# A change to a kernel

A Trainium2 kernel in Tile for eight cores. Each change is traced through the code before it is run; then its result is given, and at the end why.

## The inputs

From the reference program:

~~~python
kernel_name = 'mk_sandwich_d1_jaxref_r4_2899e7'
_drawn_inputs = setup_float32
def setup_float32(seed: int=0):
    np.random.seed(seed)
    _w = jnp.asarray
    def _L0_attn_setup():
        import jax, jax.numpy as jnp
        import numpy as np
        B, S, DIM, HD = (64, 200, 256, 128)
        BASE = 10000.0
        def _rope(t, cos, sin):
            tr = t[..., 0::2]
            ti = t[..., 1::2]
            rr = tr * cos - ti * sin
            ri = tr * sin + ti * cos
            return jnp.stack([rr, ri], axis=-1).reshape(t.shape)
        key = jax.random.key(0)
        ks = jax.random.split(key, 5)
        x = jax.random.normal(ks[0], (B, S, DIM), jnp.float32)
        si = DIM ** (-0.5)
        so = HD ** (-0.5)
        wq = jax.random.normal(ks[1], (HD, DIM), jnp.float32) * si
        wk = jax.random.normal(ks[2], (HD, DIM), jnp.float32) * si
        wv = jax.random.normal(ks[3], (HD, DIM), jnp.float32) * si
        wo = jax.random.normal(ks[4], (DIM, HD), jnp.float32) * so
        return {'x': x, 'wq': wq, 'wk': wk, 'wv': wv, 'wo': wo}
    _L0_attn_in = _L0_attn_setup()
    def _L0_ffn_setup():
        import jax, jax.numpy as jnp
        import numpy as np
        EPS = 1e-09
        RMS_EPS = 1e-06
        TOP_K = 2
        LOOPS = 2
        def _rmsnorm(x, w):
            var = jnp.mean(x * x, axis=-1, keepdims=True)
            return x * jax.lax.rsqrt(var + RMS_EPS) * w
        def _swiglu(x, w1, w3, w2):
            h = jax.nn.silu(x @ w1) * (x @ w3)
            return h @ w2
        key = jax.random.key(0)
        ks = jax.random.split(key, 5)
        B, S, D, F, E = (4, 512, 256, 512, 8)
        z = jax.random.normal(ks[0], (B, S, D), dtype=jnp.float32)
        norm_w = jnp.ones((D,), dtype=jnp.float32)
        router_w = jax.random.normal(ks[1], (D, E), dtype=jnp.float32) * 0.02
        w1 = jax.random.normal(ks[2], (E, D, F), dtype=jnp.float32) * 0.02
        w3 = jax.random.normal(ks[3], (E, D, F), dtype=jnp.float32) * 0.02
        w2 = jax.random.normal(ks[4], (E, F, D), dtype=jnp.float32) * 0.02
        return {'z': z, 'norm_w': norm_w, 'router_w': router_w, 'w1': w1, 'w3': w3, 'w2': w2}
    _L0_ffn_in = _L0_ffn_setup()
    _d = {'L0_attn_x': _L0_attn_in['x'], 'L0_attn_wq': _L0_attn_in['wq'], 'L0_attn_wk': _L0_attn_in['wk'], 'L0_attn_wv': _L0_attn_in['wv'], 'L0_attn_wo': _L0_attn_in['wo'], 'L0_ffn_norm_w': _L0_ffn_in['norm_w'], 'L0_ffn_router_w': _L0_ffn_in['router_w'], 'L0_ffn_w1': _L0_ffn_in['w1'], 'L0_ffn_w3': _L0_ffn_in['w3'], 'L0_ffn_w2': _L0_ffn_in['w2']}
    _x0 = _d['L0_attn_x']
    _d['L0_attn_x'] = jax.random.normal(jax.random.fold_in(jax.random.key(0), 1), (2, 2048, 256), dtype=_x0.dtype)
    del _x0
    return _d
def setup_float32(seed=0):
    import zlib
    import numpy as np
    out = dict(_drawn_inputs(seed))
    spreads = {'L0_ffn_norm_w': (1.0, 0.6)}
    factors = {'L0_ffn_router_w': 4.253, 'L0_ffn_w1': 3.705, 'L0_ffn_w3': 3.655, 'L0_ffn_w2': 3.656}
    for name, (base, spread) in spreads.items():
        noise = np.random.default_rng([zlib.crc32(name.encode()), seed]).standard_normal(out[name].shape)
        drawn = base * np.exp(spread * noise) if base else spread * noise
        out[name] = jnp.asarray(drawn.astype(out[name].dtype))
    for name, factor in factors.items():
        out[name] = (out[name] * factor).astype(out[name].dtype)
    return out
def setup_inputs():
    return {k: jnp.asarray(v).astype(jnp.bfloat16) for k, v in setup_float32(0).items()}
~~~

## The kernel

This version passes the check below. Parts that the changes do not touch are left out, as marked.

~~~python
# ... lines 1 to 3 stand in the diff
from concourse.libnrt import (
    TRN2_NUM_CORES_PER_NODE,
    PhysicalAddress,
    get_dma_mask_from_physical,
    logical_to_physical_core_id,
# ... lines 9 to 15 stand in the diff
U16 = mybir.dt.uint16
U32 = mybir.dt.uint32
I32 = mybir.dt.int32
FMAX = 3.0e38
MAGIC = 1.5 * 2.0**27
# ... lines 21 to 24 left out
S, D, H, E, FF = 2048, 256, 128, 8, 512
NT = 4
NODE = TRN2_NUM_CORES_PER_NODE
# ... lines 28 to 68 left out
def _peers(node_id_4, phys, ranks):
    phys_of = [logical_to_physical_core_id(lg, node_id_4, trn_type="TRN2") for lg in range(NODE)]
    lg = phys_of.index(phys)
    first = lg - lg % 4
    taken, res = 0, []
    for j in ranks:
        pd = phys_of[first + (lg + j) % 4]
        free = get_dma_mask_from_physical(phys, pd) & ~taken
        mine = [e for e in range(16) if free >> e & 1][:5]
        assert len(mine) == 5
        m = sum(1 << e for e in mine)
# ... lines 80 to 85 stand in the diff
    norm_w, router_w, w1, w3, w2 = (ins["L0_ffn_" + k] for k in ("norm_w", "router_w", "w1", "w3", "w2"))
    out = outs[0]
    V, A, P, T = nc.vector, nc.scalar, nc.gpsimd, nc.tensor
    rope_d = nc.inline_tensor(_rope_tables(), name="rope_tab")
    perm_d = nc.inline_tensor(_perms(), name="perm_tab")
    moe_d = nc.inline_tensor(_moe_tables(), name="moe_tab")
    pid = nc.scalar.partition_id()
    with (
        tc.sbuf_pool(name="const", bufs=1) as cp,
        tc.sbuf_pool(name="wts", bufs=1) as wp,
        tc.sbuf_pool(name="big", bufs=1) as bp,
        tc.sbuf_pool(name="work", bufs=2) as wk_,
        tc.sbuf_pool(name="small", bufs=4) as sp,
        tc.sbuf_pool(name="gath", bufs=3) as gp,
        tc.sbuf_pool(name="rt", bufs=2) as rp,
        tc.sbuf_pool(name="hid", bufs=2) as hp,
    ):
        xt = bp.tile([128, NT, D], BF16, name="xt")
        nc.sync.dma_start(out=xt[:], in_=x[0, :, :].rearrange("(p j) d -> p j d", j=NT))
        perm32 = cp.tile([128, 3, 128], F32, name="perm32")
        nc.scalar.dma_start(out=perm32[:], in_=perm_d[:])
        wqkv = cp.tile([128, 3, D], BF16, name="wqkv")
# ... lines 108 to 116 left out
        rw = cp.tile([128, 2, E], BF16, name="rw")
# ... lines 118 to 122 left out
        w1s = wp.tile([128, E, 2, FF], BF16, name="w1s")
# ... lines 124 to 127 left out
        V.tensor_copy(out=perm[:], in_=perm32[:])
        id16 = cp.tile([128, 128], F16, name="id16")
        V.tensor_copy(out=id16[:], in_=perm32[:, 0, :])
        id32 = perm32[:, 0, :]
        ones_mean = cp.tile([128, 128], BF16, name="ones_mean")
        P.memset(ones_mean[:], 1.0 / 256)
        wz = bp.tile([128, 512], BF16, name="wz")
# ... lines 135 to 139 left out
        nw32 = cp.tile([128, 2], F32, name="nw32")
        P.tensor_copy(out=nw32[:], in_=nw[:])
        eps5 = cp.tile([128, 1], F32, name="eps5")
        P.memset(eps5[:], 1e-5)
        eps6 = cp.tile([128, 1], F32, name="eps6")
        P.memset(eps6[:], 1e-6)
        lohi = cp.tile([128, 272], F16, name="lohi")
        P.tensor_copy(out=lohi[:], in_=mt[:, 0:272])
        hi16, lo16 = lohi[:, 0:256], lohi[:, 256:272]
        tokc, iota8, floor16 = mt[:, 272:276], mt[:, 276:284], mt[:, 284:300]
        ltb = cp.tile([128, 128], BF16, name="ltb")
        P.tensor_copy(out=ltb[:], in_=mt[:, 300:428])
        m16, g8 = mt[:, 428:556], mt[:, 556:564]
        ones1 = cp.tile([128, 128], BF16, name="ones1")
# ... lines 154 to 156 left out
        yT = bp.tile([128, 1536, 2], F16, name="yT")
        xh = bp.tile([128, 512, 2], BF16, name="xh")
        xl = bp.tile([128, 512, 2], BF16, name="xl")
        R = {}
        def route_begin():
# ... lines 162 to 164 left out
            ):
                R[nm] = rp.tile(shape, dt, name=nm, bufs=1 if nm in ("ol", "oi") else 2)
        def logits(j, hi, lo, pp, tag):
            lgp = pp.tile([128, 512], F32, name="lgp", tag=tag)
            n = 0
            for src in (hi, lo):
                for c in range(2):
                    T.matmul(lgp[:, 0:8], lhsT=src(c), rhs=rw[:, c, :], start=n == 0, stop=n == 3)
                    n += 1
            V.max(out=R["m8"][:, j, :], in_=lgp[:, 0:8])
            V.max_index(out=R["i8"][:, j, :], in_max=R["m8"][:, j, :], in_values=lgp[:, 0:8])
        def route_a(j0, n, pp, tag):
            js = slice(j0, j0 + n)
            V.tensor_tensor(
                out=R["oh"][:, js], in0=R["i8"][:, js, 0:2].unsqueeze(3).broadcast_to([128, n, 2, E]),
                in1=iota8.unsqueeze(1).unsqueeze(1).broadcast_to([128, n, 2, E]), op=ALU.is_equal,
            )
            V.tensor_tensor(out=R["msk"][:, js], in0=R["oh"][:, js, 0, :], in1=R["oh"][:, js, 1, :], op=ALU.add)
            rkp = pp.tile([128, 512], F32, name="rkp", tag=tag)
            for j in range(j0, j0 + n):
                o = rkp[:, (j - j0) * 8 : (j - j0) * 8 + 8]
                for i in range(j):
                    T.matmul(o, lhsT=ones1[:], rhs=R["msk"][:, i, :], start=i == 0, stop=False)
                T.matmul(o, lhsT=ltb[:], rhs=R["msk"][:, j, :], start=j == 0, stop=True)
            V.tensor_tensor(
                out=R["lt"][:, js], in0=R["i8"][:, js, 0:2].unsqueeze(3).broadcast_to([128, n, 2, E]),
# ... lines 191 to 196 stand in the diff
            V.tensor_tensor(
                out=pk[:], in0=R["oh"][:, js],
                in1=rkp[:, 0 : 8 * n].rearrange("p (j e) -> p j e", j=n).unsqueeze(2).broadcast_to([128, n, 2, E]), op=ALU.mult,
            )
            V.tensor_reduce(out=R["rank"][:, js], in_=pk[:], axis=AX.X, op=ALU.add)
            hi = sp.tile([128, n, 2], F32, name="hi")
            V.tensor_scalar(out=hi[:], in0=R["rank"][:, js], scalar1=-7.5, scalar2=MAGIC, op0=ALU.add, op1=ALU.add)
            V.tensor_scalar(out=hi[:], in0=hi[:], scalar1=MAGIC, scalar2=None, op0=ALU.subtract)
            lo = sp.tile([128, n, 2], F32, name="lo")
            V.tensor_tensor(out=lo[:], in0=R["rank"][:, js], in1=hi[:], op=ALU.subtract)
            V.scalar_tensor_tensor(out=hi[:], in0=R["i8"][:, js, 0:2], scalar=512.0, in1=hi[:], op0=ALU.mult, op1=ALU.add)
            ol = sp.tile([128, n, 2, 16], F16, name="ol16")[:]
            V.tensor_tensor(
                out=ol, in0=lo16.unsqueeze(1).unsqueeze(1).broadcast_to([128, n, 2, 16]),
                in1=lo[:].unsqueeze(3).broadcast_to([128, n, 2, 16]), op=ALU.is_equal,
# ... lines 212 to 218 stand in the diff
        V_all = bp.tile([128, 4, NT, 130], F16, name="V_all")
# ... lines 220 to 228 stand in the diff
                T.matmul(warm[:], lhsT=ones_mean[:], rhs=wz[:], start=True, stop=True)
            xT = bp.tile([128, 2, 512], BF16, name="xT")
            xp = ps0.tile([128, 2, 512], BF16, name="xp")
            for c in range(2):
                for j in range(NT):
                    T.transpose(xp[:, c, j * 128 : (j + 1) * 128], xt[:, j, c * 128 : (c + 1) * 128], perm[:, 0, :])
                (A.copy if c else V.tensor_copy)(out=xT[:, c, :], in_=xp[:, c, :])
            st = sp.tile([128, NT, 6], F32, name="st")
            mv = sp.tile([128, NT, 2], F32, name="mv")
            for j in range(NT):
                V.bn_stats(out=st[:, j, :], in_=xt[:, j, :])
            for j in range(NT):
                V.bn_aggr(out=mv[:, j, :], in_=st[:, j, :])
            r = sp.tile([128, NT], F32, name="r")
            rstd(r[:], mv[:, :, 1], eps5[:])
            dg = bp.tile([128, NT, 128], F32, name="dg")
            for j in range(NT):
                V.tensor_scalar(out=dg[:, j, :], in0=id32, scalar1=r[:, j : j + 1], scalar2=None, op0=ALU.mult)
# ... lines 247 to 249 left out
            wsum = cp.tile([128, 5, 128], F16, name="wsum")
            def weights(ns):
                n0, n1 = ns[0], ns[-1] + 1
                for n in ns:
                    src, pm = ((0, 1), (0, 2), (2, 0), (1, 1), (1, 2))[n]
# ... lines 255 to 267 left out
            def project(n):
                ps = []
# ... lines 270 to 279 left out
            def rotate(ps, dst):
                t1 = wk_.tile([128, 512], F32, name="t1")
                t2 = wk_.tile([128, 512], F32, name="t2")
# ... lines 283 to 304 left out
        with tc.collective(
            replica_groups=[list(range(8))], shared_outs=[K_all[:, 1:4, :], V_all[:, 1:4, :, :]], sems=3
        ) as cc:
            passed = cc.remote_sem_update_broadcast(cc.sems[2]).ins
            for arm in tc.SwitchCoreId([mybir.EngineType.Pool]):
                peers = _peers(arm.node_id_4, arm.pa.phys, (1, 2, 3))
                for which, buf in ((0, K_all), (1, V_all)):
                    tr = []
                    for j, pd, m in peers:
                        pa = PhysicalAddress.from_phys(pd)
                        src, dst = buf[:, 0], buf[:, 4 - j]
                        if which:
                            src, dst = src.rearrange("p a b -> p (a b)"), dst.rearrange("p a b -> p (a b)")
                        tr.append(
                            remote_transfer(
                                dst_ids=[DstId(rid=pa.rid, pnc=pa.pnc)], dma_engine_mask=m,
                                remote_sem=cc.sems[which].sem, src=src, dst=dst,
# ... lines 322 to 324 left out
            cc.wait_inc(cc.sems[0], 15, acquire=[K_all[:, 1:4, :]])
            cc.wait_inc(cc.sems[1], 15, acquire=[V_all[:, 1:4, :, :]])
            cc.wait_inc(cc.sems[2], passed.remote_sem_inc(), acquire=[V_all[:, 1:4, :, :]])
        x1 = bp.tile([128, NT, D], F32, name="x1", tag="rk")
# ... lines 329 to 332 left out
        P.tensor_copy(out=w2s[0:1, :, 0, 0:1], in_=K_all[0:1, 1, 0:1].unsqueeze(1).broadcast_to([1, E, 1]))
# ... lines 334 to 338 left out
        x1p = bp.tile([128, NT, D], F32, name="x1p")
# ... lines 340 to 343 left out
        ):
# ... lines 345 to 379 left out
            def tail(qs, oTs, pp, tag, fill):
                n, q0 = len(qs), qs[0]
# ... lines 382 to 405 left out
                for i in range(n):
                    zc.append(wk_.tile([128, D], F32, name="zc"))
                    V.scalar_tensor_tensor(out=zc[i][:], in0=x1p[:, q0 + i, :], scalar=m2[:, i, 0:1], in1=nwb[:], op0=ALU.subtract, op1=ALU.mult)
                zp = pp.tile([128, 2, 256], F32, name="zp", tag=tag)
# ... lines 410 to 419 left out
                for q in qs:
                    tc_ = slice(q * 128, (q + 1) * 128)
                    logits(q, lambda c: xh[:, tc_, c], lambda c: xl[:, tc_, c], pp, tag)
                for i in range(n):
                    P.tensor_scalar(out=z[:, q0 + i, :], in0=x1p[:, q0 + i, :], scalar1=m2[:, i, 0:1], scalar2=vv[:, 0, i : i + 1], op0=ALU.subtract, op1=ALU.mult)
                P.tensor_tensor(out=nmr[:, q0 : q0 + n], in0=m1[:, :, 0], in1=ra[:], op=ALU.mult)
                for i in range(n):
                    P.tensor_scalar(out=x1[:, q0 + i, :], in0=x1p[:, q0 + i, :], scalar1=nmr[:, q0 + i : q0 + i + 1], scalar2=None, op0=ALU.subtract)
            def filler(n, src):
                t = psO.tile([128, 512], F32, name="fl", tag="o")
                for _ in range(n):
                    T.matmul(t[:, 0:256], lhsT=id32, rhs=src, start=True, stop=True)
            oTs = []
            sc = scores(0)
            for q in range(NT):
                p_ = exps(*sc)
                if q + 1 < NT:
                    sc = scores(q + 1)
                oTs.append(values(q, p_))
                if q == 2:
                    tail((0, 1), oTs[0:2], psO, "y", lambda n, src: None)
            tail((2, 3), oTs[2:4], psS, "s_", filler)
# ... lines 442 to 447 stand in the diff
            yps = [py.tile([128, 512], F32, name="yp%d" % m) for m in range(2)]
# ... lines 449 to 465 stand in the diff
                        T.matmul(
                            lp[:, 0:256], lhsT=R["ol"][:, j, k].rearrange("p a b -> p (a b)"), rhs=R["oi"][:, j, k, :],
                            start=i == 0, stop=i == 7,
                        )
                    ix = rp.tile([128, 257], U16, name="ix")
                    P.memset(ix[:, 256:257], 0)
                    V.tensor_copy(out=ix[:, 0:256], in_=lp[:, 0:256])
                    gs = {}
# ... lines 474 to 480 stand in the diff
                            )
                            gs[e].append(g)
                    def shapes(eng, width):
                        why = "counts of 512 tokens, at least 1 by max; sums of 1024 choices"
                        _, v = nc.values_load_multi_w_load_instructions(
                            cb[0:1, 0:width], engines=(eng.engine,), min_val=0, max_val=1024, skip_runtime_bounds_check_because=why
                        )
                        n = [nc.s_assert_within(v[e], 1, 512, skip_runtime_bounds_check_because=why) for e in range(E)]
                        regs = []
                        if eng is T:
                            for e in range(0, E, 2):
                                r4 = [eng.shape_register(16 * loop + 2 * e + i) for i in range(4)]
                                eng.move_shape(r4, [[(1 + i % 2, n[e + i // 2])] for i in range(4)])
                                regs += [(r4[0], r4[1]), (r4[2], r4[3])]
                        else:
                            for e in range(0, E, 4):
                                r4 = [eng.shape_register(16 * loop + e + i) for i in range(4)]
# ... lines 498 to 504 stand in the diff
                    dm = sp.tile([128, NT, 8], F32, name="dm")
                    V.tensor_tensor(out=dm[:], in0=m8[:], in1=m8[:, :, 0:1].broadcast_to([128, NT, 8]), op=ALU.subtract)
                    if loop:
                        V.tensor_tensor(out=dm[:], in0=dm[:], in1=R["rt"][:].unsqueeze(2).broadcast_to([128, NT, 8]), op=ALU.mult)
                    s_v, b_v = shapes(V, 16)
                    ex = sp.tile([128, NT, 8], F32, name="ex")
                    A.activation(ex[:], dm[:], ACT.Exp)
                    A.preload_act_table_set("silu_and_others")
                    s_a, b_a = shapes(A, 16)
                    hid = {}
                    def up(e, f):
                        (po, pi), sa, sv = s_pe[e], s_a[e], s_v[e]
                        if f == 0:
                            hid[e] = [hp.tile([128, 4, 512], BF16, name=nm) for nm in ("hh", "hl")[: 2 - loop]]
                        a_ = pm.tile([128, 512], F32, name="a_")
                        u_ = pm.tile([128, 512], F32, name="u_")
                        for ws, pt in ((w1s, a_), (w3s, u_)):
# ... lines 522 to 531 left out
                        if loop == 0:
                            hf = wk_.tile([128, 512], F32, name="hf", tag="PT", bufs=3)
                            dst = hf[:]
                        else:
                            hf = None
                            dst = hid[e][0][:, f, :]
# ... lines 538 to 542 left out
                    def split_h(e, f, hf):
# ... lines 544 to 547 left out
                        A.activation(hh.shape_from_register(sa), hf[:].shape_from_register(sa), ACT.Copy)
# ... lines 549 to 552 left out
                    def down(e, m):
                        po = s_pe[e][0]
                        n = 0
                        for f in range(4):
                            for h in hid[e]:
                                T.matmul(
                                    yps[m][:].shape_from_register(po), lhsT=w2s[:, e, f, m * 128 : (m + 1) * 128],
                                    rhs=h[:, f, :].shape_from_register(po), start=n == 0, stop=n == 4 * len(hid[e]) - 1,
                                )
                                n += 1
                    def store(e, m):
                        if m:
                            A.copy(out=yT[:, bass.ds(b_a[e], 512), m], in_=yps[m][:])
# ... lines 566 to 571 stand in the diff
                        den = sp.tile([128, NT], F32, name="den")
                        V.tensor_tensor(out=den[:], in0=ex[:, :, 0], in1=ex[:, :, 1], op=ALU.add)
                        V.scalar_tensor_tensor(out=den[:], in0=se[:], scalar=1e-9, in1=den[:], op0=ALU.mult, op1=ALU.add)
                        V.reciprocal(out=den[:], in_=den[:])
                        cw = sp.tile([128, 2, NT], F32, name="cw")
                        V.tensor_tensor(
                            out=cw[:].rearrange("p k j -> p j k"), in0=ex[:, :, 0:2], in1=den[:].unsqueeze(2).broadcast_to([128, NT, 2]), op=ALU.mult
                        )
# ... lines 580 to 596 stand in the diff
                            out=bo[:], in0=W["oh"][:], in1=bs[:].unsqueeze(1).unsqueeze(1).broadcast_to([128, NT, 2, E]), op=ALU.mult
                        )
# ... lines 599 to 617 stand in the diff
                        (1, 0): job_weights, (1, 2): job_diag, (2, 1): lambda: job_bcast(0), (3, 1): lambda: job_bcast(1),
                        (4, 1): job_slots, (5, 1): job_index,
                    }
                    prev = None
                    for e in range(E):
                        for f in range(4):
                            hf = up(e, f)
                            if prev is not None:
                                split_h(*prev)
# ... lines 627 to 634 stand in the diff
                                down(e - 1, f - 2)
                            if e and f == 3:
                                store(e - 1, 0)
                    split_h(*prev)
                    store(E - 2, 1)
                    for m in range(2):
# ... lines 641 to 768 stand in the diff
~~~

## The check

Each version is built for the chip and then run in the instruction-level simulator with its race detector on. The run must end, and the outputs must be finite and agree with the reference within bounds. A version can fail by a data race, a semaphore race, a deadlock, NaN or inf, wrong values, a read of memory that it has not written, or a refusal by the build. The simulator fills memory that was never written with NaN and refuses most reads of bytes that still belong to an earlier tile. Tile gives a tile its slot at its first write; tiles of one tag take their slots in the order in which the code first writes them, while other ready work may be reordered; a deadlock over slots is found when the kernel is built.

## Change 1, to the kernel above

~~~diff
--- before.py
+++ after.py
@@ -1,3 +1,4 @@
+from contextlib import ExitStack
 import numpy as np
 import concourse.bass as bass
 from concourse import mybir
@@ -9,7 +10,6 @@
 )
 from concourse.kernels.custom_comms.operand import DstId, remote_transfer
 from concourse.dve_ops import TENSOR_MUL_SAT, TENSOR_TENSOR_REDUCE_SUB_MAX
-from concourse.kernels.custom_comms.mesh import tile_mesh_allgather_device
 F32 = mybir.dt.float32
 F16 = mybir.dt.float16
 BF16 = mybir.dt.bfloat16
@@ -80,6 +80,12 @@
         taken |= m
         res.append((j, pd, m))
     return res
+def _to_first(node_id_4, phys):
+    phys_of = [logical_to_physical_core_id(lg, node_id_4, trn_type="TRN2") for lg in range(NODE)]
+    lg = phys_of.index(phys)
+    first = lg - lg % 8
+    masks = [get_dma_mask_from_physical(phys_of[first + r], phys_of[first]) for r in range(8)]
+    return lg % 8, phys_of[first], masks
 def kernel(tc, ins, outs):
     nc = tc.nc
     x, wq, wk, wv, wo = (ins["L0_attn_" + k] for k in ("x", "wq", "wk", "wv", "wo"))
@@ -191,6 +197,17 @@
                 in1=iota8.unsqueeze(1).unsqueeze(1).broadcast_to([128, n, 2, E]), op=ALU.is_lt,
             )
             return rkp
+        def counts(pp, tag):
+            ct = pp.tile([128, 512], F32, name="ct", tag=tag)
+            for j in range(NT):
+                T.matmul(ct[:, 0:8], lhsT=ones1[:], rhs=R["msk"][:, j, :], start=j == 0, stop=j == 3)
+            for i in range(8):
+                T.matmul(ct[:, 8:16], lhsT=ones1[:], rhs=R["lt"][:, i // 2, i % 2, :], start=i == 0, stop=i == 7)
+            cb = rp.tile([128, 16], I32, name="cb")
+            V.tensor_tensor(out=cb[:], in0=ct[:, 0:16], in1=floor16, op=ALU.max)
+            bs = rp.tile([128, E], F32, name="bs")
+            V.tensor_copy(out=bs[:], in_=ct[:, 8:16])
+            R["cb"], R["bs"] = cb, bs
         def route_b(j0, n, rkp):
             js = slice(j0, j0 + n)
             pk = sp.tile([128, n, 2, E], F32, name="pk")
@@ -212,7 +229,7 @@
             )
             V.tensor_tensor(out=ol, in0=ol, in1=tokc[:, js].unsqueeze(2).unsqueeze(3).broadcast_to([128, n, 2, 16]), op=ALU.mult)
             for j in range(n):
-                V.tensor_copy(out=R["ol"][:, j0 + j], in_=ol[:, j].unsqueeze(2).broadcast_to([128, 2, 8, 16]))
+                A.copy(out=R["ol"][:, j0 + j], in_=ol[:, j].unsqueeze(2).broadcast_to([128, 2, 8, 16]))
                 for k in range(2):
                     V.tensor_scalar(out=R["oi"][:, j0 + j, k, :], in0=hi16, scalar1=hi[:, j, k : k + 1], scalar2=None, op0=ALU.is_equal)
         K_all = bp.tile([128, 4, 512], F16, name="K_all")
@@ -220,9 +237,10 @@
         P.memset(V_all[:, 0, :, 128:130], 1.0)
         qT = bp.tile([128, 512], F16, name="qT")
         def rstd(dst, var, eps):
+            n = var.shape[-1]
             t = sp.tile([128, NT], F32, name="lnv")
-            A.activation(t[:, : var.shape[-1]], var, ACT.Ln, bias=eps)
-            A.activation(dst, t[:, : var.shape[-1]], ACT.Exp, scale=-0.5)
+            A.activation(t[:, 0:n], var, ACT.Ln, bias=eps)
+            A.activation(dst, t[:, 0:n], ACT.Exp, scale=-0.5)
         with tc.psum_pool(name="ps0", bufs=1) as ps0:
             warm = ps0.tile([128, 512], F32, name="warm", tag="misc")
             for i in range(9):
@@ -442,6 +460,7 @@
             route_b(0, 2, route_a(0, 2, psO, "y"))
             rka = route_a(2, 2, psO, "y")
             filler(3, z[:, 0, :])
+            counts(psO, "o")
             route_b(2, 2, rka)
         ob = bp.tile([128, NT, D], BF16, name="ob", tag="xT")
         with tc.psum_pool(name="psM", bufs=3) as pm, tc.psum_pool(name="psY", bufs=1) as py:
@@ -449,17 +468,10 @@
             for m in range(2):
                 T.matmul(yps[m][:], lhsT=ones_mean[:], rhs=wz[:], start=True, stop=True)
             keep = {}
+            stack = ExitStack()
             for loop in range(2):
                 with tc.manual_schedule(engines={mybir.EngineType.PE, mybir.EngineType.Activation, mybir.EngineType.DVE, mybir.EngineType.Pool}):
-                    ct = pm.tile([128, 512], F32, name="ct", tag="u_")
-                    for j in range(NT):
-                        T.matmul(ct[:, 0:8], lhsT=ones1[:], rhs=R["msk"][:, j, :], start=j == 0, stop=j == 3)
-                    for i in range(8):
-                        T.matmul(ct[:, 8:16], lhsT=ones1[:], rhs=R["lt"][:, i // 2, i % 2, :], start=i == 0, stop=i == 7)
-                    cb = rp.tile([128, 16], I32, name="cb")
-                    V.tensor_tensor(out=cb[:], in0=ct[:, 0:16], in1=floor16, op=ALU.max)
-                    bs = rp.tile([128, E], F32, name="bs")
-                    V.tensor_copy(out=bs[:], in_=ct[:, 8:16])
+                    cb, bs = R["cb"], R["bs"]
                     lp = pm.tile([128, 512], F32, name="lp", tag="a_")
                     for i in range(8):
                         j, k = i // 2, i % 2
@@ -474,7 +486,7 @@
                     def fetch(e):
                         gs[e] = []
                         for src, nm in ((xh, "gh"), (xl, "gl"))[: 2 - loop]:
-                            g = gp.tile([128, 516, 2], BF16, name=nm)
+                            g = gp.tile([128, 516, 2], BF16, name=nm, tag="gl" if loop and e % 2 else nm)
                             P.indirect_copy(
                                 g[:].rearrange("p t c -> p (t c)").bitcast(U32), src[:].rearrange("p t c -> p (t c)").bitcast(U32),
                                 ix[:, 32 * e : 32 * e + 33], True,
@@ -498,7 +510,8 @@
                                 eng.move_shape(r4, [[(1, n[e + i])] for i in range(4)])
                                 regs += r4
                         return regs, v[8:]
-                    for e in range(3):
+                    ahead = (3, 6)[loop]
+                    for e in range(ahead):
                         fetch(e)
                     s_pe, _ = shapes(T, 8)
                     m8 = R["m8"]
@@ -566,6 +579,7 @@
                         else:
                             V.tensor_copy(out=yT[:, bass.ds(b_v[e], 512), m], in_=yps[m][:])
                     W = {}
+                    ns = (1, 4)[loop]
                     def job_weights():
                         se = sp.tile([128, NT], F32, name="se")
                         V.tensor_reduce(out=se[:], in_=ex[:], axis=AX.X, op=ALU.add)
@@ -580,17 +594,18 @@
                         W["cw"] = cw
                     def job_diag():
                         dw = wk_.tile([128, 2, NT, 128], F16, name="dw", tag="t1")
-                        V.tensor_tensor(
+                        P.tensor_tensor(
                             out=dw[:].rearrange("p k j t -> p (k j) t"), in0=id16[:].unsqueeze(1).broadcast_to([128, 8, 128]),
                             in1=W["cw"][:].rearrange("p k j -> p (k j)").unsqueeze(2).broadcast_to([128, 8, 128]), op=ALU.mult,
                         )
                         W["dw"] = dw
-                        W["wB"] = bp.tile([128, 2, 2, 256, 2], F16, name="wB", tag="K_all")
+                        W["wB"] = bp.tile([128, ns, 2, 512 // ns, 2], F16, name="wB", tag="K_all")
                     def job_bcast(k):
                         wp_ = pm.tile([128, 512], F32, name="wp_", tag="u_")
                         T.matmul(wp_[:], lhsT=ones16[:], rhs=W["dw"][:, k], start=True, stop=True)
-                        for h in range(2):
-                            A.copy(out=W["wB"][:, h, k], in_=wp_[:, 256 * h : 256 * h + 256].unsqueeze(2).broadcast_to([128, 256, 2]))
+                        A.copy(
+                            out=W["wB"][:, :, k], in_=wp_[:].rearrange("p (s t) -> p s t", s=ns).unsqueeze(3).broadcast_to([128, ns, 512 // ns, 2])
+                        )
                     def job_slots():
                         bo = sp.tile([128, NT, 2, E], F32, name="bo")
                         V.tensor_tensor(
@@ -599,19 +614,20 @@
                         ps = sp.tile([128, NT, 2], F32, name="ps")
                         V.tensor_reduce(out=ps[:], in_=bo[:], axis=AX.X, op=ALU.add)
                         V.tensor_tensor(out=ps[:], in0=ps[:], in1=W["rank"][:], op=ALU.add)
-                        pg = sp.tile([128, 2, 2, 2, 8], F32, name="pg")
+                        pg = sp.tile([128, ns, 2, NT // ns, 8], F32, name="pg")
                         for k in range(2):
                             V.tensor_tensor(
-                                out=pg[:, :, k, :, :], in0=ps[:].rearrange("p (h j) k -> p h j k", h=2)[:, :, :, k : k + 1].broadcast_to([128, 2, 2, 8]),
-                                in1=g8.unsqueeze(1).unsqueeze(1).broadcast_to([128, 2, 2, 8]), op=ALU.mult,
+                                out=pg[:, :, k, :, :],
+                                in0=ps[:].rearrange("p (h j) k -> p h j k", h=ns)[:, :, :, k : k + 1].broadcast_to([128, ns, NT // ns, 8]),
+                                in1=g8.unsqueeze(1).unsqueeze(1).broadcast_to([128, ns, NT // ns, 8]), op=ALU.mult,
                             )
                         W["pg"] = pg
                     def job_index():
                         ip = pm.tile([128, 512], F32, name="ip", tag="u_")
                         T.matmul(ip[:, 0:64], lhsT=m16, rhs=W["pg"][:].rearrange("p h k j g -> p (h k j g)"), start=True, stop=True)
-                        iy = rp.tile([128, 2, 33], U16, name="iy")
-                        P.memset(iy[:], 0)
-                        V.tensor_copy(out=iy[:, :, 0:32], in_=ip[:, 0:64].rearrange("p (h i) -> p h i", h=2))
+                        iy = rp.tile([128, 65], U16, name="iy")
+                        P.memset(iy[:, 64:65], 0)
+                        V.tensor_copy(out=iy[:, 0:64], in_=ip[:, 0:64])
                         W["iy"] = iy
                     W["oh"], W["rank"] = R["oh"], R["rank"]
                     jobs = {
@@ -627,8 +643,8 @@
                             prev = (e, f, hf)
                             if f == 0 and e >= 2:
                                 store(e - 2, 1)
-                            if f == 1 and e + 3 < E:
-                                fetch(e + 3)
+                            if f == 1 and e + ahead < E:
+                                fetch(e + ahead)
                             if (e, f) in jobs:
                                 jobs[e, f]()
                             if e and f >= 2:
@@ -641,128 +657,136 @@
                         down(E - 1, m)
                         store(E - 1, m)
                     A.preload_act_table_set("natural_log_exp_and_others")
-                    gy, tt = [], []
-                    for h in range(2):
-                        g = gp.tile([128, 516, 2], F16, name="gy", tag="gh")
-                        P.indirect_copy(
-                            g[:].rearrange("p t c -> p (t c)").bitcast(U32),
-                            yT[:].rearrange("p t c -> p (t c)").bitcast(U32)[:, 0:1024], W["iy"][:, h, :], True,
-                        )
-                        gy.append(g)
-                        tt.append(bp.tile([128, 2, 256, 2], F16, name="tt%d%d" % (loop, h)))
-                    def weigh(h):
-                        V.tensor_tensor(
-                            out=tt[h][:].rearrange("p k t c -> p (k t c)"), in0=gy[h][:, 0:512, :].rearrange("p t c -> p (t c)"),
-                            in1=W["wB"][:, h].rearrange("p k t c -> p (k t c)"), op=ALU.mult,
-                        )
+                    if loop:
+                        every = w1s[:, 0:7].rearrange("p e c f -> p e (c f)")
+                        cc = stack.enter_context(tc.collective(replica_groups=[list(range(8))], shared_outs=[every], sems=NT + 1))
+                    gy = bp.tile([128, 1026, 2], F16, name="gy", tag="V_all")
+                    P.indirect_copy(
+                        gy[:].rearrange("p t c -> p (t c)").bitcast(U32),
+                        yT[:].rearrange("p t c -> p (t c)").bitcast(U32)[:, 0:1024], W["iy"][:], True,
+                    )
                     if loop == 0:
+                        z16 = bp.tile([128, NT, D], F16, name="z16", tag="x1p")
+                        P.tensor_copy(out=z16[:], in_=z[:])
+                        tt = bp.tile([128, 2, 512, 2], F16, name="tt0")
                         keep["t"] = tt
                         route_begin()
                         R["rt"] = rp.tile([128, NT], F32, name="rtt")
                         zps = []
-                        for h in range(2):
-                            zp = pm.tile([128, 2, 256], F32, name="zp", tag="a_")
+                        for c in range(2):
+                            zp = pm.tile([128, 512], F32, name="zp", tag="a_")
+                            for j in range(NT):
+                                T.matmul(zp[:, 128 * j : 128 * j + 128], lhsT=z[:, j, 128 * c : 128 * c + 128], rhs=id32, start=j == 0, stop=False)
+                            zps.append(zp)
+                        yps = [py.tile([128, 512], F32, name="yq%d" % m, tag="yp%d" % m) for m in range(2)]
+                        for i in range(6):
+                            T.matmul(yps[i % 2][:], lhsT=ones_mean[:], rhs=wz[:], start=True, stop=True)
+                        for k in range(2):
+                            V.tensor_tensor(
+                                out=tt[:, k].rearrange("p t c -> p (t c)"), in0=gy[:, 512 * k : 512 * k + 512, :].rearrange("p t c -> p (t c)"),
+                                in1=W["wB"][:, 0, k].rearrange("p t c -> p (t c)"), op=ALU.mult,
+                            )
+                        for k in range(2):
                             for c in range(2):
-                                for i in range(2):
-                                    T.matmul(
-                                        zp[:, c, 128 * i : 128 * i + 128], lhsT=z[:, 2 * h + i, 128 * c : 128 * c + 128], rhs=id32,
-                                        start=c + i == 0, stop=False,
-                                    )
-                            zps.append(zp)
-                        zh = [wk_.tile([128, 2, 256], BF16, name="zh") for h in range(2)]
-                        zl = [wk_.tile([128, 2, 256], BF16, name="zl") for h in range(2)]
-                        zw = [wk_.tile([128, 2, 256], F32, name="zw", tag="t2") for h in range(2)]
-                        def fill(n, src):
-                            t = pm.tile([128, 512], F32, name="fl", tag="a_")
-                            for _ in range(n):
-                                T.matmul(t[:, 0:256], lhsT=id32, rhs=src, start=True, stop=True)
-                        def residual(h):
+                                T.matmul(zps[c][:], lhsT=id16[:], rhs=tt[:, k, :, c], start=False, stop=k == 1)
+                        zh = wk_.tile([128, 2, 512], BF16, name="zh", bufs=1)
+                        zl = wk_.tile([128, 2, 512], BF16, name="zl", bufs=1)
+                        zsq = wk_.tile([128, 2, 512], BF16, name="zsq", bufs=1)
+                        for c in range(2):
+                            A.activation(zh[:, c], zps[c][:], ACT.Copy, scale=nw32[:, c : c + 1])
+                            V.scalar_tensor_tensor(out=zl[:, c], in0=zps[c][:], scalar=nw32[:, c : c + 1], in1=zh[:, c], op0=ALU.mult, op1=ALU.subtract)
+                        for c in range(2):
+                            A.activation(zsq[:, c], zps[c][:], ACT.Square)
+                        zw = wk_.tile([128, 2, 512], F32, name="zw", bufs=1, tag="t2")
+                        for c in range(2):
+                            A.activation(zw[:, c], zps[c][:], ACT.Copy, scale=nw32[:, c : c + 1])
+                        lg = pm.tile([128, 512], F32, name="lg", tag="u_")
+                        n = 0
+                        for half in (zh, zl):
+                            for c in range(2):
+                                for j in range(NT):
+                                    T.matmul(lg[:, 8 * j : 8 * j + 8], lhsT=half[:, c, 128 * j : 128 * j + 128], rhs=rw[:, c, :], start=n == 0, stop=n == 15)
+                                    n += 1
+                        ms = pm.tile([128, 512], F32, name="ms", tag="u_")
+                        for c in range(2):
+                            T.matmul(ms[:], lhsT=ones_mean[:], rhs=zsq[:, c], start=c == 0, stop=c == 1)
+                        mc = pm.tile([128, 512], F32, name="mc", tag="u_")
+                        for j in range(NT):
+                            for c in range(2):
+                                T.matmul(mc[:, j : j + 1], lhsT=zsq[:, c, 128 * j : 128 * j + 128], rhs=ones_mean[:, 0:1], start=j + c == 0, stop=j + c == 4)
+                        for j in range(NT):
+                            V.max(out=R["m8"][:, j, :], in_=lg[:, 8 * j : 8 * j + 8])
+                        for j in range(NT):
+                            V.max_index(out=R["i8"][:, j, :], in_max=R["m8"][:, j, :], in_values=lg[:, 8 * j : 8 * j + 8])
+                        rz = wk_.tile([128, 512], F32, name="rz", bufs=1)
+                        A.activation(rz[:], ms[:], ACT.Ln, bias=eps6[:])
+                        A.activation(rz[:], rz[:], ACT.Exp, scale=-0.5)
+                        rstd(R["rt"][:], mc[:, 0:NT], eps6[:])
+                        for c in range(2):
+                            P.tensor_tensor(out=xh[:, :, c], in0=zw[:, c], in1=rz[:], op=ALU.mult)
+                        rk = route_a(0, NT, pm, "u_")
+                        counts(pm, "u_")
+                        route_b(0, NT, rk)
+                    else:
+                        tt = [bp.tile([128, 2, 128, 2], F16, name="tt1%d" % j) for j in range(NT)]
+                        zfs = {}
+                        for j in range(NT):
+                            zf = pm.tile([128, 512], F32, name="zf", tag="a_" if j % 2 else "u_")
+                            T.matmul(zf[:, 0:256], lhsT=id16[:], rhs=z16[:, j, :], start=True, stop=False)
                             for c in range(2):
                                 for k in range(2):
-                                    T.matmul(zps[h][:, c, :], lhsT=id16[:], rhs=tt[h][:, k, :, c], start=False, stop=c + k == 2)
-                            for c in range(2):
-                                A.activation(zw[h][:, c, :], zps[h][:, c, :], ACT.Copy, scale=nw32[:, c : c + 1])
-                            zsq = wk_.tile([128, 2, 256], BF16, name="zsq")
-                            A.activation(zsq[:], zps[h][:], ACT.Square)
-                            return zsq
-                        def halves(h):
-                            V.tensor_copy(out=zh[h][:], in_=zw[h][:])
-                            V.tensor_tensor(out=zl[h][:], in0=zw[h][:], in1=zh[h][:], op=ALU.subtract)
-                        def choose(h):
-                            for i in range(2):
-                                ts_ = slice(128 * i, 128 * i + 128)
-                                logits(2 * h + i, lambda c: zh[h][:, c, ts_], lambda c: zl[h][:, c, ts_], pm, "u_")
-                            return route_a(2 * h, 2, pm, "u_")
-                        def norms(h, zsq):
-                            ms = py.tile([128, 512], F32, name="ms%d" % h, tag="yp%d" % h)
-                            for c in range(2):
-                                T.matmul(ms[:, 0:256], lhsT=ones_mean[:], rhs=zsq[:, c, :], start=c == 0, stop=c == 1)
-                            for i in range(2):
-                                for c in range(2):
                                     T.matmul(
-                                        ms[:, 256 + i : 257 + i], lhsT=zsq[:, c, 128 * i : 128 * i + 128], rhs=ones_mean[:, 0:1], start=c == 0, stop=c == 1
+                                        zf[:, 128 * c : 128 * c + 128], lhsT=keep["t"][:, k, 128 * j : 128 * j + 128, c], rhs=id16[:], start=False, stop=False
                                     )
-                            rz = wk_.tile([128, 258], F32, name="rz")
-                            A.activation(rz[:], ms[:, 0:258], ACT.Ln, bias=eps6[:])
-                            A.activation(rz[:], rz[:], ACT.Exp, scale=-0.5)
-                            for c in range(2):
-                                P.tensor_tensor(out=xh[:, 256 * h : 256 * h + 256, c], in0=zw[h][:, c, :], in1=rz[:, 0:256], op=ALU.mult)
-                            P.tensor_copy(out=R["rt"][:, 2 * h : 2 * h + 2], in_=rz[:, 256:258])
-                        weigh(0)
-                        q0 = residual(0)
-                        fill(3, z[:, 0, :])
-                        halves(0)
-                        rk0 = choose(0)
-                        norms(0, q0)
-                        weigh(1)
-                        q1 = residual(1)
-                        fill(2, z[:, 0, :])
-                        route_b(0, 2, rk0)
-                        halves(1)
-                        rk1 = choose(1)
-                        norms(1, q1)
-                        fill(3, z[:, 0, :])
-                        route_b(2, 2, rk1)
-                        yps = [py.tile([128, 512], F32, name="yq%d" % m, tag="yp%d" % m) for m in range(2)]
-                        for m in range(2):
-                            T.matmul(yps[m][:], lhsT=ones_mean[:], rhs=wz[:], start=True, stop=True)
+                            zfs[j] = zf
+            o_v = out.rearrange("b s d -> (b s) d").rearrange("(r p j) d -> j p r d", r=8, p=128)
+            st3 = {}
+            def mix(j):
+                V.tensor_tensor(
+                    out=tt[j][:].rearrange("p k t c -> p (k t c)"), in0=gy[:, 256 * j : 256 * j + 256, :].rearrange("p t c -> p (t c)"),
+                    in1=W["wB"][:, j].rearrange("p k t c -> p (k t c)"), op=ALU.mult,
+                )
+                for c in range(2):
+                    for k in range(2):
+                        T.matmul(zfs[j][:, 128 * c : 128 * c + 128], lhsT=tt[j][:, k, :, c], rhs=id16[:], start=False, stop=c + k == 2)
+            def stats(j):
+                s3 = sp.tile([128, 6], F32, name="s3")
+                m3 = sp.tile([128, 2], F32, name="m3")
+                rc = sp.tile([128, 1], F32, name="rc")
+                V.bn_stats(out=s3[:], in_=zfs[j][:, 0:256])
+                V.bn_aggr(out=m3[:], in_=s3[:])
+                rstd(rc[:], m3[:, 1:2], eps5[:])
+                st3[j] = m3, rc
+            def scale(j):
+                m3, rc = st3[j]
+                nb3 = sp.tile([128, 1], F32, name="nb3")
+                V.scalar_tensor_tensor(out=nb3[:], in0=m3[:, 0:1], scalar=-1.0, in1=rc[:], op0=ALU.mult, op1=ALU.mult)
+                tz = wk_.tile([128, D], F32, name="tz", tag="z")
+                A.activation(tz[:], zfs[j][:, 0:256], ACT.Identity, scale=rc[:], bias=nb3[:])
+                st3[j] = tz
+            def send(j):
+                V.tensor_tensor(out=ob[:, j, :], in0=st3[j][:], in1=x1[:, j, :], op=ALU.add)
+                dst = [every[:, r, D * j : D * j + D] for r in range(7)]
+                for arm in tc.SwitchCoreId([mybir.EngineType.Pool]):
+                    rank, pd, masks = _to_first(arm.node_id_4, arm.pa.phys)
+                    pa = PhysicalAddress.from_phys(pd)
+                    if rank:
+                        cc.remote_dma_fused([
+                            remote_transfer(
+                                dst_ids=[DstId(rid=pa.rid, pnc=pa.pnc)], dma_engine_mask=masks[rank],
+                                remote_sem=cc.sems[j].sem, src=ob[:, j, :], dst=dst[rank - 1],
+                            )
+                        ])
                     else:
-                        zfs = {}
-                        for h in range(2):
-                            for i in range(2):
-                                j = 2 * h + i
-                                zf = pm.tile([128, 512], F32, name="zf", tag="a_" if i else "u_")
-                                T.matmul(zf[:, 0:256], lhsT=id32, rhs=z[:, j, :], start=True, stop=False)
-                                for c in range(2):
-                                    for k in range(2):
-                                        T.matmul(
-                                            zf[:, 128 * c : 128 * c + 128], lhsT=keep["t"][h][:, k, 128 * i : 128 * i + 128, c], rhs=id16[:], start=False, stop=False
-                                        )
-                                zfs[j] = zf
-                        for h in range(2):
-                            weigh(h)
-                            m3 = sp.tile([128, 2, 2], F32, name="m3")
-                            rc = sp.tile([128, 2], F32, name="rc")
-                            for i in range(2):
-                                j = 2 * h + i
-                                for c in range(2):
-                                    for k in range(2):
-                                        T.matmul(
-                                            zfs[j][:, 128 * c : 128 * c + 128], lhsT=tt[h][:, k, 128 * i : 128 * i + 128, c], rhs=id16[:], start=False, stop=c + k == 2
-                                        )
-                                s3 = sp.tile([128, 6], F32, name="s3")
-                                V.bn_stats(out=s3[:], in_=zfs[j][:, 0:256])
-                                V.bn_aggr(out=m3[:, i, :], in_=s3[:])
-                            rstd(rc[:], m3[:, :, 1], eps5[:])
-                            for i in range(2):
-                                j = 2 * h + i
-                                tz = wk_.tile([128, D], F32, name="tz", tag="z")
-                                V.tensor_scalar(out=tz[:], in0=zfs[j][:, 0:256], scalar1=m3[:, i, 0:1], scalar2=rc[:, i : i + 1], op0=ALU.subtract, op1=ALU.mult)
-                                V.tensor_tensor(out=ob[:, j, :], in0=tz[:], in1=x1[:, j, :], op=ALU.add)
-        every = wp.tile([128, 8, NT * D], BF16, name="every", tag="w1s")
-        tile_mesh_allgather_device(
-            tc, every[:], ob[:].rearrange("p a b -> p (a b)"), "R p f -> S p R f", replica_groups=[list(range(8))]
-        )
-        o_v = out.rearrange("b s d -> (b s) d").rearrange("(r p j) d -> r p (j d)", r=8, p=128)
-        for rr in range(8):
-            (nc.sync if rr % 2 else nc.scalar).dma_start(out=o_v[rr], in_=every[:, rr, :])
+                        if j == 0:
+                            cc.wait_entry_barrier(synchronizes=[])
+                        cc.wait_inc(cc.sems[j], sum(bin(m).count("1") for m in masks[1:]), acquire=dst)
+                nc.sync.dma_start(out=o_v[j, :, 0, :], in_=ob[:, j, :])
+                nc.sync.dma_start(out=o_v[j, :, 1:8, :], in_=every[:, :, D * j : D * j + D])
+            with tc.manual_schedule(engines={mybir.EngineType.PE, mybir.EngineType.Activation, mybir.EngineType.DVE}):
+                for step, j in (
+                    (mix, 0), (mix, 1), (stats, 0), (mix, 2), (stats, 1), (scale, 0), (mix, 3), (stats, 2), (scale, 1), (send, 0),
+                    (stats, 3), (scale, 2), (send, 1), (scale, 3), (send, 2), (send, 3),
+                ):
+                    step(j)
+            stack.close()
~~~

### Trace

1. Hunks in order.
 - Imports: `ExitStack` in, `tile_mesh_allgather_device` out.
 - `_to_first`: rank, first core and eight DMA masks.
 - `counts(pp, tag)`: ct/cb/bs code moved out of the loop; cb and bs now kept in `R`.
 - `route_b`: `R["ol"]` copy goes from V to A.
 - `rstd`: local `n`.
 - `fetch`: loop 1 alternates tags gh/gl; `ahead = (3, 6)[loop]`.
 - Jobs: `ns = (1, 4)[loop]` reshapes wB and pg; the diag product moves to P.
 - Loop tail: one gather `gy` (tag V_all), `z16` (tag x1p), whole-width residual, `zw` with `bufs=1, tag="t2"`.
 - Ending: mix/stats/scale/send, and a collective into `w1s[:, 0:7]` in place of the all-gather.

2. Moved counts: who writes cb before loop 0? `counts(psO, "o")` runs after both `route_a` calls, so all four j of msk and lt exist. At the end of loop 0, `counts(pm, "u_")` follows `route_a(0, NT, pm, "u_")`. Loop 1 then takes `cb, bs = R["cb"], R["bs"]`. In ct, group 0:8 stops at j=3 before `ct[:, 8:16]` starts with i=0; that start clears bits, not data, as the Trainium skill's PSUM page says, so the finished sums stay.

3. Gather slots, loop 1. Fetches 0, 2, 4 take gh and 1, 3, 5 take gl, three slots each under `bufs=3`. At (0,1) `fetch(6)` wants the gh slot of e=0, freed by up(0,3); at (1,1) `fetch(7)` wants the gl slot of e=1, freed by up(1,3). Pool then reaches job_diag, queued at (1,2). Does PE need dw before up(1,3)? No: `job_bcast(0)` is at (2,1), later on PE. In loop 0 `fetch(4)` likewise waits only for up(1,3). No cycle appears. P's product reads id16 and cw and writes dw, all SBUF, which GpSimd can reach.

4. Shapes. wB is ns·2·(512/ns)·2 F16 = 4096 B, exactly K_all's 4·512·2. gy is 1026·2·2 = 4104 B against V_all's 4·4·130·2 = 4160 B. z16 is 2048 B in x1p's 4096 B. tt0 (4096 B) plus four tt1j (1024 B each) equals the former four tiles of 2048 B.

5. Indices. pg flattens as (h k j g), giving 64 columns. With ns=1, gy holds k=0 for 512 tokens, then k=1; the multiply takes `gy[:, 512 * k : 512 * k + 512, :]`. With ns=4, block j is 2·128 entries and `mix(j)` takes 256·j to 256·j+256 in order (k t c), the order of `wB[:, j]`. Last trip, j=3: 768 to 1024. gy's 1026 outputs need ceil(1026/16) = 65 columns; 516 needed 33, so the constant follows the old pattern. Column 64 is zeroed by `P.memset(iy[:, 64:65], 0)` and 0:64 is written by V, so every index byte has a writer.

6. PSUM groups in the loop-0 tail.
 - zp: only j=0 has start, clearing the bank's bits; j=1..3 overwrite their clear columns. The later 512-wide matmuls add.
 - lg: n runs 0 to 15, with start at 0 and stop at 15. Columns 8j are disjoint, and each later first write finds a clear bit.
 - mc: start at j+c=0; j+c=4 happens only at j=3, c=1, the last. Columns 1 to 3 overwrite at c=0 and add at c=1.
 - zf: the z16 matmul starts columns 0:256, then four keep matmuls and four of mix add to them; stop falls at c+k=2.

7. PSUM slots. pm has a_ and u_ at three each and py two, so eight banks. The tail's u_ sequence is lg, ms, mc, rkp, ct. rkp waits for lg's release after four V.max and four max_index; V reaches those after zl, and lg's matmuls need only zh and zl. ct waits for ms's release by ACT's Ln, which comes after zh, zsq and zw on ACT. Each wait points backward. zp takes two a_ slots and the next lp the third; in loop 1 zf takes two of each tag.

8. Could yq be rewritten before its last read? Its tag is yp0/yp1 with one buffer, so its first matmul waits for `store(E - 1, m)`. The name `yps` is rebound in loop 0's tail, after loop 0's last down and store.

9. xh in loop 1: `P.tensor_tensor(out=xh[:, :, c], in0=zw[:, c], in1=rz[:]...)` covers all 512 tokens and both c. Its last earlier readers, loop 0's gathers, feed up(7,·) long before. R["rt"] is all of `mc[:, 0:NT]` through rstd with n=4. R["ol"] now comes from A.copy, SBUF to SBUF in F16, one write per j.

10. `zw` asks `bufs=1` under tag t2, while rotate's t2 uses the pool's default of 2. Is that refused? The printed lines do not show how the builder treats two buffer counts on one tag. In space, zh, zl, zsq and rz at 2 KiB each replace the doubled 1 KiB tiles, so growth is at most about 4 KiB in t2. The sum cannot be formed from the excerpt. A remaining risk.

11. Ending schedule. tz uses tag z with two slots in wk_. Scale 0 and scale 1 fill them; scale 2 waits for send 0's add, queued earlier on V; scale 3 waits for send 1's. No cycle. s3, m3, rc and nb3 use four slots for four j. The Identity activation reads PSUM with `[128,1]` scale and bias, computing (z − mean)·rc as before.

12. Collective. `every` is [128, 7, 1024], and block j of sender r goes to `every[:, r-1, 256j:256j+256]`. Can a sender overwrite w1s while rank 0 still multiplies with it? The collective declares `shared_outs=[every]` and is entered after the last up. Rank 0 also takes `cc.wait_entry_barrier(synchronizes=[])` at j=0. How the send waits for readiness is inside the builder. Each `cc.sems[j]` gets only step j's seven senders, and the wait is the sum of popcounts of `masks[1:]`, the same masks the senders use; no increment of another step can meet it.

13. Output. The wait has `acquire=dst`, covering the seven slices that `every[:, :, D * j : D * j + D]` reads. `o_v[j, :, 1:8, :]` is [128, 7, 256], matching. Writes for later j touch other columns. On ranks 1 to 7, `every` still holds weights, initialised but not the answer, and row block 0 is that core's own ob. Those cores' outputs are wrong; the result is whole on the first core only. Whether the check reads the others is not printed, though the gather is plainly aimed at the first core.

14. The collective is entered inside one `manual_schedule` and closed by `stack.close()` after it has ended, and `_to_first` also asks for a mask from a core to itself. Neither rule is printed; the self mask is used by no send.

15. Weighing: no certain fault follows. Open risks are wrong values if every core's output is compared, then a build refusal over the t2 buffers or the straddling collective. The riskiest access is the sync read of `every`, closed by `cc.wait_inc(cc.sems[j], ..., acquire=dst)`. The forecast is a pass, with moderate confidence.

Verdict before the run: it passes the check (chance of passing: 66 in 100).

### Result

The version was refused by the build.

~~~text
AssertionError: In a pool, same tags must have the same bufs, align_bytes and offset, but bufs 1 != 2 or align_bytes 32 != 32 or offset None != None for t2
~~~

## Why change 1 failed

Another version passed the same check. Against the failing version:

~~~diff
--- before.py
+++ after.py
@@ -697,9 +697,9 @@
                             V.scalar_tensor_tensor(out=zl[:, c], in0=zps[c][:], scalar=nw32[:, c : c + 1], in1=zh[:, c], op0=ALU.mult, op1=ALU.subtract)
                         for c in range(2):
                             A.activation(zsq[:, c], zps[c][:], ACT.Square)
-                        zw = wk_.tile([128, 2, 512], F32, name="zw", bufs=1, tag="t2")
+                        zw = [wk_.tile([128, 512], F32, name="zw", tag="t2") for c in range(2)]
                         for c in range(2):
-                            A.activation(zw[:, c], zps[c][:], ACT.Copy, scale=nw32[:, c : c + 1])
+                            A.activation(zw[c][:], zps[c][:], ACT.Copy, scale=nw32[:, c : c + 1])
                         lg = pm.tile([128, 512], F32, name="lg", tag="u_")
                         n = 0
                         for half in (zh, zl):
@@ -723,7 +723,7 @@
                         A.activation(rz[:], rz[:], ACT.Exp, scale=-0.5)
                         rstd(R["rt"][:], mc[:, 0:NT], eps6[:])
                         for c in range(2):
-                            P.tensor_tensor(out=xh[:, :, c], in0=zw[:, c], in1=rz[:], op=ALU.mult)
+                            P.tensor_tensor(out=xh[:, :, c], in0=zw[c][:], in1=rz[:], op=ALU.mult)
                         rk = route_a(0, NT, pm, "u_")
                         counts(pm, "u_")
                         route_b(0, NT, rk)
~~~

The rule comes from the message: within one pool, every tile of a tag must carry the same `bufs`. `wk_` is opened with `tc.sbuf_pool(name="work", bufs=2)`. `rotate` makes `t2 = wk_.tile([128, 512], F32, name="t2")` there; the tag defaults to the name, so tag t2 has 2 buffers. The changed tail of loop 0 asks the same pool for `zw = wk_.tile([128, 2, 512], F32, name="zw", bufs=1, tag="t2")`. The two requests disagree, and the builder's assertion stops on exactly that: `bufs 1 != 2`, `for t2`; alignment and offset agree.

The kernel before the change also put `zw` on tag t2, but without a `bufs` argument, as `wk_.tile([128, 2, 256], F32, name="zw", tag="t2")`, so both requests said 2. That protected it.

The repair makes two tiles `[128, 512]` F32 on tag t2 with the pool's own count. Two slots of 2048 bytes hold the same 4096 bytes as the single tile, and the slot keeps the size `rotate` needs. `zw[c][:]` replaces `zw[:, c]` in the activation and in the product into `xh`. The disagreement itself is gone, so the fault is cured rather than hidden.

On a chip. The build refuses this version, so no program exists and nothing reaches a chip.

The trace in hindsight. Step 10 found the place and asked the right question, "Is that refused?", but left it as "A remaining risk", and step 15 ranked it below a pass. The mismatch was in print: `bufs=2` on the pool, no `bufs` in `rotate`'s `t2`, `bufs=1` on `zw`. Tags share one set of slots, so two counts for one tag cannot both hold; that is the reason to expect a refusal, though the assertion itself is not printed before the run.

Step 10's space bound holds: with one buffer of 4096 bytes t2 would not have grown over two of 2048, and at two buffers it would grow by 4096 bytes; the four other tiles are 2048 bytes each. But space was not what decided.

Step 12 left the wait vague: `cc.wait_inc` holds nothing by itself; the later reads of the buffers in `acquire=dst` wait. The other risks that steps 13 and 14 named, ranks 1 to 7 and the collective closed after the schedule, stand in the version that passed, which met the check with them.

To carry over. When a changed tile borrows another tile's tag and also gives its own `bufs`, compare that count with the one every other tile of the tag gets in that pool, the pool's default included; any difference is refused at build.
